# A change to a kernel

A Trainium2 kernel in Tile for eight cores. Each change is traced through the code before it is run; then its result is given, and at the end why.

## The inputs

The reference program's inputs, by name, type and shape, before any split over the cores:

~~~text
L0_attn_a_x: bfloat16 [8, 512, 256]
L0_attn_a_Win: bfloat16 [256, 512]
L0_attn_a_bin_: bfloat16 [512]
L0_attn_a_Bp: bfloat16 [512, 16]
L0_attn_a_Cp: bfloat16 [16, 512]
L0_attn_a_Dp: bfloat16 [512]
L0_attn_a_Wout: bfloat16 [512, 256]
L0_attn_a_bout: bfloat16 [256]
L0_attn_b_Wqkv: bfloat16 [768, 256]
L0_attn_b_Wout: bfloat16 [256, 256]
L0_ffn_router_w: bfloat16 [16, 256]
L0_ffn_bias: bfloat16 [16]
L0_ffn_gate_w: bfloat16 [16, 256, 256]
L0_ffn_up_w: bfloat16 [16, 256, 256]
L0_ffn_down_w: bfloat16 [16, 256, 256]
L0_ffn_sh_gate_w: bfloat16 [256, 512]
L0_ffn_sh_up_w: bfloat16 [256, 512]
L0_ffn_sh_down_w: bfloat16 [512, 256]
~~~

## The kernel

This version passes the check below.

~~~python
import ml_dtypes
import numpy as np
import concourse.bass as bass
import concourse.tile as tile
from concourse import mybir
from concourse.kernels.custom_comms.mesh import tile_mesh_allgather_device
F32 = mybir.dt.float32
BF16 = mybir.dt.bfloat16
I32 = mybir.dt.int32
ACT = mybir.ActivationFunctionType
ALU = mybir.AluOpType
AX = mybir.AxisListType
P = 128
NBLK = 4
D = 256
E = 16
H = 16
CAP = 64
def input_shard_spec():
    return {"L0_attn_a_x": (("core_a", "core_b", "hbm"), None, None)}
def kernel(tc, ins, outs):
    nc = tc.nc
    out = outs[0]
    from contextlib import ExitStack
    with ExitStack() as es:
        const = es.enter_context(tc.sbuf_pool(name="const", bufs=1))
        wts = es.enter_context(tc.sbuf_pool(name="wts", bufs=1))
        act = es.enter_context(tc.sbuf_pool(name="act", bufs=1))
        work = es.enter_context(tc.sbuf_pool(name="work", bufs=4))
        small = es.enter_context(tc.sbuf_pool(name="small", bufs=2))
        sp = es.enter_context(tc.sbuf_pool(name="sp", bufs=2))
        psU = es.enter_context(tc.psum_pool(name="psU", bufs=4))
        psB = es.enter_context(tc.psum_pool(name="psB", bufs=1))
        psC = es.enter_context(tc.psum_pool(name="psC", bufs=2))
        i = np.arange(P)
        ex = i[None, :] - i[:, None]
        tabs = [np.eye(P), ex >= 0, ex > 0]
        for dlt in range(4):
            n = ex + P * dlt
            tabs.append(np.where(n >= 0, 0.9 ** np.maximum(n, 0).astype(np.float64), 0.0))
        tabs.append(np.tile(np.arange(1, P + 1), (P, 1)))
        tabs.append((i[:, None] // 16 == np.arange(-8, 16)[None, :]).astype(np.float64))
        cbf_np = np.concatenate([t.astype(np.float64) for t in tabs], axis=1).astype(ml_dtypes.bfloat16)
        par = (i // 16) % 2
        beat_np = np.where(np.arange(4)[None, :] < np.arange(4)[:, None], -1e-37, 0.0).reshape(1, 16).repeat(P, 0)
        cf_np = np.concatenate(
            [
                np.stack([(par == 0) * 0.25, (par == 1) * 0.25], 1),
                beat_np,
            ],
            axis=1,
        ).astype(np.float32)
        cbf_d = nc.inline_tensor(cbf_np, name="cbf_tab")
        cf_d = nc.inline_tensor(cf_np, name="cf_tab")
        x0 = act.tile([P, NBLK, D], BF16, name="x0")
        xsrc = ins["L0_attn_a_x"][0].rearrange("(b p) d -> p b d", p=P)
        nc.sync.dma_start(out=x0[:, 0:2], in_=xsrc[:, 0:2])
        nc.sync.dma_start(out=x0[:, 2:4], in_=xsrc[:, 2:4])
        cbf = const.tile([P, 8 * P + 24], BF16, name="cbf")
        identt = const.tile([P, P], BF16, name="identt")
        nc.scalar.dma_start(out=identt[:], in_=cbf_d[:, 0:P])
        win = wts.tile([P, 2, 512], BF16, name="win")
        nc.scalar.dma_start(out=win[:], in_=ins["L0_attn_a_Win"][:, :].rearrange("(p k) f -> p k f", k=2))
        wouta = wts.tile([P, 4, D], BF16, name="wouta")
        nc.scalar.dma_start(out=wouta[:], in_=ins["L0_attn_a_Wout"][:, :].rearrange("(p k) f -> p k f", k=4))
        nc.scalar.dma_start(out=cbf[:, P:], in_=cbf_d[:, P:])
        cf = const.tile([P, cf_np.shape[1]], F32, name="cf")
        nc.scalar.dma_start(out=cf[:], in_=cf_d[:])
        ident = identt[:]
        tri = cbf[:, P : 2 * P]
        ustr = cbf[:, 2 * P : 3 * P]
        decay = cbf[:, 3 * P : 7 * P].rearrange("p (d t) -> p d t", t=P)
        iota1 = cbf[:, 7 * P : 8 * P]
        headsel2 = cbf[:, 8 * P :]
        headsel = headsel2[:, 8:16]
        pm = cf[:, 0:2]
        beat = cf[:, 2:18].rearrange("p (i j) -> p i j", i=4)
        mhalf_t = const.tile([P, 2], F32, name="mhalf_t")
        nc.vector.memset(mhalf_t[:], -0.5)
        mhalf = mhalf_t[:]
        onesrow = const.tile([1, P], BF16, name="onesrow")
        nc.vector.memset(onesrow[:], 1.0)
        onescol = const.tile([P, 1], BF16, name="onescol")
        nc.vector.memset(onescol[:], 1.0)
        warm = const.tile([P, 512], BF16, name="warm")
        nc.vector.memset(warm[:], 0.0)
        nc.scalar.activation(warm[0:1, 0:2], mhalf[0:1, :], ACT.Silu)
        bin_ = wts.tile([P, 4], BF16, name="bin_")
        nc.sync.dma_start(out=bin_[:], in_=ins["L0_attn_a_bin_"][:].rearrange("(p k) -> p k", k=4))
        cp = wts.tile([16, 512], BF16, name="cp")
        nc.sync.dma_start(out=cp[:], in_=ins["L0_attn_a_Cp"][:, :])
        bp = wts.tile([P, 4, 16], BF16, name="bp")
        nc.sync.dma_start(out=bp[:], in_=ins["L0_attn_a_Bp"][:, :].rearrange("(p k) j -> p k j", k=4))
        dp = wts.tile([P, 4], BF16, name="dp")
        nc.sync.dma_start(out=dp[:], in_=ins["L0_attn_a_Dp"][:].rearrange("(p k) -> p k", k=4))
        bout = wts.tile([1, D], BF16, name="bout")
        rw = wts.tile([E, D], BF16, name="rw")
        biasb = wts.tile([P, E], BF16, name="biasb")
        shg = wts.tile([P, 2, 512], BF16, name="shg")
        shu = wts.tile([P, 2, 512], BF16, name="shu")
        shd = wts.tile([P, 4, D], BF16, name="shd")
        wq = wts.tile([P, 6, D], BF16, name="wq")
        wo = wts.tile([P, 2, D], BF16, name="wo")
        nc.sync.dma_start(out=wq[:], in_=ins["L0_attn_b_Wqkv"][:, :].rearrange("(m p) d -> p m d", p=P))
        nc.sync.dma_start(out=wo[:], in_=ins["L0_attn_b_Wout"][:, :].rearrange("(m p) d -> p m d", p=P))
        nc.sync.dma_start(out=shg[:], in_=ins["L0_ffn_sh_gate_w"][:, :].rearrange("(p k) f -> p k f", k=2))
        nc.sync.dma_start(out=shu[:], in_=ins["L0_ffn_sh_up_w"][:, :].rearrange("(p k) f -> p k f", k=2))
        nc.sync.dma_start(out=shd[:], in_=ins["L0_ffn_sh_down_w"][:, :].rearrange("(p k) f -> p k f", k=4))
        gwa, uwa, dwa = [wts.tile([P, E, 2, D], BF16, name=nm) for nm in ("gate", "up", "down")]
        gw, uw, dw = [[t[:, e] for e in range(E)] for t in (gwa, uwa, dwa)]
        for j in range(E // 2):
            for w_, nm in ((gwa, "gate"), (uwa, "up"), (dwa, "down")):
                nc.sync.dma_start(
                    out=w_[:, 2 * j : 2 * j + 2], in_=ins[f"L0_ffn_{nm}_w"][2 * j : 2 * j + 2].rearrange("e (p k) f -> p e k f", k=2)
                )
        def transpose_to(dst, src_list):
            n = len(src_list)
            w = src_list[0].shape[0]
            pt = psC.tile([P, n * w], BF16, name="pt", tag="m")
            for i, s in enumerate(src_list):
                nc.tensor.transpose(pt[:, i * w : (i + 1) * w], s, ident[:w, :w])
            nc.scalar.copy(dst, pt[:])
        def ln_scale(xin, hf, keep=False):
            st = small.tile([P, 2, 6], F32, name="st")
            mv = small.tile([P, 2, 2], F32, name="mv")
            rs = small.tile([P, 2], F32, name="rs")
            for i in range(2):
                nc.vector.bn_stats(out=st[:, i], in_=xin[:, 2 * hf + i])
            for i in range(2):
                nc.vector.bn_aggr(out=mv[:, i], in_=st[:, i])
            nc.vector.tensor_scalar(out=rs[:], in0=mv[:, :, 1], scalar1=1e-5, scalar2=None, op0=ALU.add)
            nc.gpsimd.tensor_tensor(out=rs[:], in0=rs[:], in1=mhalf, op=ALU.pow)
            return mv, rs
        def ln_apply(xin, xnb, xnT, hf, mv, rs, split=True):
            ln_rows(xin, xnb, hf, mv, rs)
            ln_cols(xnb, xnT, hf, split)
        def ln_rows(xin, xnb, hf, mv, rs):
            for i in range(2):
                b = 2 * hf + i
                nc.vector.tensor_scalar(
                    out=xnb[:, b], in0=xin[:, b], scalar1=mv[:, i, 0:1], scalar2=rs[:, i : i + 1], op0=ALU.subtract, op1=ALU.mult
                )
        def ln_cols(xnb, xnT, hf, split=False):
            for i in range(2):
                b = 2 * hf + i
                pt = psC.tile([P, 2, P], BF16, name="pt", tag="m")
                for k in range(2):
                    nc.tensor.transpose(pt[:, k], xnb[:, b, k::2], ident)
                dst = xnT[:, :, b * P : (b + 1) * P]
                if i == 0 or not split:
                    nc.vector.tensor_copy(out=dst, in_=pt[:])
                else:
                    nc.scalar.copy(dst, pt[:])
        def layernorm_T(xin, xnb, xnT, hf):
            ln_apply(xin, xnb, xnT, hf, *ln_scale(xin, hf), split=False)
        def route_steps(xnT, blocks, mx, tiles):
            nb = len(blocks)
            lg = psC.tile([P, nb, E], F32, name="lg", tag="m")
            for i, b in enumerate(blocks):
                for k in range(2):
                    nc.tensor.matmul(
                        lg[:, i], lhsT=xnT[:, k, b * P : (b + 1) * P], rhs=rwt[:, k], start=(i == 0 and k == 0), stop=(i == nb - 1 and k == 1)
                    )
            yield
            v = nc.vector
            t = lambda n, *s, dt=F32: small.tile([P, *s], dt, name=f"{n}_{nb}", bufs=1)
            th = t("th", nb, E)
            nc.scalar.activation(th[:], lg[:], ACT.Tanh, scale=0.5)
            yield
            sc = t("sc", nb, E)
            v.tensor_scalar(out=sc[:], in0=th[:], scalar1=0.5, scalar2=0.5, op0=ALU.mult, op1=ALU.add)
            s = t("s", 4 * nb, 6)
            bias4 = biasb[:].rearrange("p (g j) -> p g j", j=4).unsqueeze(1)
            v.tensor_tensor(
                out=s[:, :, 0:4].rearrange("p (b g) j -> p b g j", b=nb), in0=sc[:].rearrange("p b (g j) -> p b g j", j=4),
                in1=bias4.to_broadcast([P, nb, 4, 4]), op=ALU.add,
            )
            v.tensor_copy(out=s[:, :, 4:6], in_=s[:, :, 0:2])
            s4 = s[:, :, 0:4]
            pr = t("pr", 4 * nb, 2, 4)
            v.tensor_tensor(out=pr[:, :, 0], in0=s4, in1=s[:, :, 1:5], op=ALU.add)
            v.tensor_tensor(out=pr[:, :, 1], in0=s4, in1=s[:, :, 2:6], op=ALU.add)
            gs = t("gs", nb, 4)
            v.tensor_reduce(
                out=gs[:].rearrange("p b g -> p (b g)"), in_=pr[:].rearrange("p q a j -> p q (a j)"), axis=AX.X, op=ALU.max
            )
            df = t("df", nb, 4, 4)
            v.tensor_tensor(
                out=df[:], in0=gs[:].unsqueeze(2).to_broadcast([P, nb, 4, 4]),
                in1=gs[:].unsqueeze(3).to_broadcast([P, nb, 4, 4]), op=ALU.subtract,
            )
            v.tensor_tensor(out=df[:], in0=df[:], in1=beat.unsqueeze(1).to_broadcast([P, nb, 4, 4]), op=ALU.is_gt)
            rk = t("rk", 4 * nb)
            v.tensor_reduce(out=rk[:].rearrange("p (b g) -> p b g", b=nb), in_=df[:], axis=AX.X, op=ALU.add)
            gm = t("gm", 4 * nb, dt=I32)
            v.tensor_scalar(out=gm[:], in0=rk[:], scalar1=1.5, scalar2=None, op0=ALU.is_lt)
            mk = t("mk", nb, E)
            nc.gpsimd.memset(mk[:], -1.0)
            v.copy_predicated(
                mk[:].rearrange("p b (g j) -> p (b g) j", j=4), gm[:].unsqueeze(2).to_broadcast([P, 4 * nb, 4]), s4
            )
            m8 = t("m8", nb, 8)
            v8 = t("v8", nb, 8)
            nc.gpsimd.memset(v8[:], 3e38)
            for i in range(nb):
                v.max(out=m8[:, i], in_=mk[:, i])
            v.tensor_copy(out=v8[:, :, 0:4], in_=m8[:, :, 0:4])
            rp = t("rp", nb, 24)
            pad = t("pad", nb, 24)
            nc.gpsimd.memset(pad[:, :, E:], 3e38)
            v.tensor_copy(out=pad[:, :, 0:E], in_=mk[:])
            for i in range(nb):
                v.match_replace(out=rp[:, i], in_to_replace=v8[:, i], in_values=pad[:, i], imm_value=-3e38)
            sgb = t("sgb", nb, E, dt=BF16)
            v.tensor_tensor(out=sgb[:], in0=rp[:, :, 0:E], in1=mk[:], op=ALU.not_equal)
            yield
            pq = psC.tile([P, nb, E], F32, name="pq", tag="m")
            nc.tensor.matmul(pq[:].rearrange("p b e -> p (b e)"), lhsT=ustr, rhs=sgb[:].rearrange("p b e -> p (b e)"), start=True, stop=True)
            q, cw = tiles
            v.scalar_tensor_tensor(out=q, in0=pq[:], scalar=1.0, in1=sgb[:], op0=ALU.add, op1=ALU.mult)
            tw = t("tw", nb, E)
            v.tensor_tensor(out=tw[:], in0=sgb[:], in1=sc[:], op=ALU.mult)
            den = t("den", nb, 1)
            v.tensor_reduce(out=den[:, :, 0], in_=tw[:], axis=AX.X, op=ALU.add)
            v.tensor_scalar(out=den[:], in0=den[:], scalar1=1e-20, scalar2=None, op0=ALU.add)
            rec = t("rec", nb, 1)
            v.reciprocal(rec[:], den[:])
            v.scalar_tensor_tensor(out=cw, in0=tw[:], scalar=1.25, in1=rec[:].to_broadcast([P, nb, E]), op0=ALU.mult, op1=ALU.mult)
            pn = psC.tile([1, nb * E], F32, name="pn", tag="m")
            nc.tensor.matmul(pn[:], lhsT=onescol[:], rhs=sgb[:].rearrange("p b e -> p (b e)"), start=True, stop=True)
            v.tensor_reduce(out=mx, in_=pn[:], axis=AX.X, op=ALU.max)
        def run(gen, n=10**6):
            for _ in range(n):
                if next(gen, "end") == "end":
                    return
        def route(*args):
            run(route_steps(*args))
        def load_flag(cnt, limit, nm):
            top = small.tile([1, 1], F32, name="top" + nm)
            nc.vector.tensor_reduce(out=top[:], in_=cnt, axis=AX.X, op=ALU.max)
            flag = small.tile([1, 1], I32, name="flag" + nm)
            nc.vector.tensor_scalar(out=flag[:], in0=top[:], scalar1=limit, scalar2=None, op0=ALU.is_gt)
            return flag
        def slot_tiles():
            return (
                    sp.tile([P, 2, E, CAP], BF16, name="pmat"), sp.tile([P, 2, E, CAP], BF16, name="pc"),
                    sp.tile([P, 2, E, 2, CAP], BF16, name="xg"), sp.tile([P, 2, 8, P], BF16, name="pct"),
                )
        def dispatch(xb, q, cw, tiles=None, groups=(0, 1)):
            tiles = tiles or slot_tiles()
            run(dispatch_steps(xb, q, cw, tiles, groups))
            return tiles
        def dispatch_steps(xb, q, cw, tiles, groups=(0, 1), both=True):
            pmat, pc, xg, pct = tiles
            for g in groups:
                es_ = slice(8 * g, 8 * g + 8)
                for i in range(2):
                    nc.vector.tensor_tensor(
                        out=pmat[:, i, es_], in0=iota1[:, 0:CAP].unsqueeze(1).to_broadcast([P, 8, CAP]),
                        in1=q[i][:, es_].unsqueeze(2).to_broadcast([P, 8, CAP]), op=ALU.is_equal,
                    )
                    nc.gpsimd.tensor_tensor(
                        out=pc[:, i, es_], in0=pmat[:, i, es_], in1=cw[i][:, es_].unsqueeze(2).to_broadcast([P, 8, CAP]), op=ALU.mult
                    )
                yield
                for i in range(2):
                    for k in range(2):
                        pg = psU.tile([P, 8, CAP], F32, name="pg", tag="up")
                        nc.tensor.matmul(
                            pg[:].rearrange("p e s -> p (e s)"), lhsT=xb[i][k],
                            rhs=pmat[:, i, es_].rearrange("p e s -> p (e s)"), start=True, stop=True,
                        )
                        dst = xg[:, k, es_, i]
                        if k == 0 or not both:
                            nc.scalar.copy(dst, pg[:])
                        else:
                            nc.vector.tensor_copy(out=dst, in_=pg[:])
                    yield
        def scatter_T(pc, pct, g):
            pt = psB.tile([P, 2, 4, P], BF16, name="pt", tag="py")
            for i in range(2):
                for j in range(4):
                    e = 8 * g + 2 * j
                    nc.tensor.transpose(pt[:, i, j], pc[:, i, e : e + 2].rearrange("p e s -> p (e s)"), ident)
            nc.scalar.copy(pct[:, :, 4 * g : 4 * g + 4], pt[:])
        def glu_tile(ps, hh, mode):
            g = ps[:, 0]
            sg_ = work.tile([P, D], BF16, name="sg_")
            if mode == "silu":
                nc.scalar.activation(sg_[:], g, ACT.Silu)
                nc.vector.scalar_tensor_tensor(out=hh, in0=sg_[:], scalar=2.0, in1=ps[:, 1], op0=ALU.mult, op1=ALU.mult)
                return
            th = work.tile([P, D], F32, name="th")
            nc.scalar.activation(th[:], g, ACT.Tanh, scale=0.5)
            if mode == "pool":
                gs_ = work.tile([P, D], BF16, name="gs_")
                nc.scalar.copy(gs_[:], g)
                nc.gpsimd.tensor_scalar(out=th[:], in0=th[:], scalar1=1.0, scalar2=None, op0=ALU.add)
                nc.gpsimd.tensor_tensor(out=sg_[:], in0=th[:], in1=gs_[:], op=ALU.mult)
            else:
                nc.vector.scalar_tensor_tensor(out=sg_[:], in0=th[:], scalar=1.0, in1=g, op0=ALU.add, op1=ALU.mult)
            nc.vector.tensor_tensor(out=hh, in0=sg_[:], in1=ps[:, 1], op=ALU.mult)
        def shared_gate(xnT, hf):
            tok = slice(hf * 256, hf * 256 + 256)
            parts = []
            for f in range(4):
                ps = psU.tile([P, 2, D], F32, name="ps", tag="up")
                for w in range(2):
                    for k in range(2):
                        nc.tensor.matmul(
                            ps[:, w], lhsT=(shg, shu)[w][:, k, f::4], rhs=xnT[:, k, tok],
                            start=(w == 0 and k == 0), stop=(w == 1 and k == 1),
                        )
                sg_ = work.tile([P, D], BF16, name="sg_")
                nc.scalar.activation(sg_[:], ps[:, 0], ACT.Silu)
                parts.append((ps, sg_))
            return parts
        def shared_mul(parts, hs=None):
            hs = hs or act.tile([P, 4, D], BF16, name="hsh", bufs=2)
            for f, (ps, sg_) in enumerate(parts):
                nc.vector.scalar_tensor_tensor(out=hs[:, f], in0=sg_[:], scalar=2.0, in1=ps[:, 1], op0=ALU.mult, op1=ALU.mult)
            return hs
        def shared_up(xnT, hf, hs=None):
            hs = hs or act.tile([P, 4, D], BF16, name="hsh", bufs=2)
            run(shared_steps(xnT, hf, hs))
            return hs
        def shared_steps(xnT, hf, hs):
            tok = slice(hf * 256, hf * 256 + 256)
            for f in range(4):
                ps = psU.tile([P, 2, D], F32, name="ps", tag="up")
                for w in range(2):
                    for k in range(2):
                        nc.tensor.matmul(
                            ps[:, w], lhsT=(shg, shu)[w][:, k, f::4], rhs=xnT[:, k, tok],
                            start=(w == 0 and k == 0), stop=(w == 1 and k == 1),
                        )
                glu_tile(ps, hs[:, f], "silu")
                yield
        def half(xnb, q, cw, hf):
            bs = (2 * hf, 2 * hf + 1)
            return [[xnb[:, b, k::2] for k in range(2)] for b in bs], [q[:, b] for b in bs], [cw[:, b] for b in bs]
        def experts(slots, hf, hs, mode, finish):
            first = [True]
            pmat, pc, xg, pct = slots
            if callable(hs):
                hs = hs()
            acc = psB.tile([P, 2, D], F32, name="acc", tag="acc")
            def add_to_acc(i, lhsT, rhs, last=False):
                nc.tensor.matmul(acc[:, i], lhsT=lhsT, rhs=rhs, start=first[0], stop=last)
                first[0] = False
            if hs is not None:
                for f in range(4):
                    for i in range(2):
                        add_to_acc(i, hs[:, f, i * P : (i + 1) * P], shd[:, f])
            hh_, ys = {}, {}
            def up(j):
                hh = work.tile([P, 2, 2, 2 * CAP], BF16, name="hh")
                for a in range(2):
                    e = 2 * j + a
                    ps = psU.tile([P, 2, 2, 2 * CAP], F32, name="ps", tag="up")
                    for w in range(2):
                        for f in range(2):
                            for k in range(2):
                                nc.tensor.matmul(
                                    ps[:, w, f], lhsT=(gw, uw)[w][e][:, k, f::2], rhs=xg[:, k, e].rearrange("p b s -> p (b s)"),
                                    start=(w == 0 and f == 0 and k == 0), stop=(w == 1 and f == 1 and k == 1),
                                )
                    glu_tile(ps[:].rearrange("p w f t -> p w (f t)"), hh[:, a].rearrange("p f t -> p (f t)"), mode)
                hh_[j] = hh
            def down(j):
                hh = hh_[j]
                py = psB.tile([P, 2, D], F32, name="py", tag="py")
                for i in range(2):
                    for f in range(2):
                        for a in range(2):
                            nc.tensor.matmul(
                                py[a * CAP : (a + 1) * CAP, i], lhsT=hh[:, a, f, i * CAP : (i + 1) * CAP], rhs=dw[2 * j + a][:, f],
                                start=(i == 0 and f == 0), stop=(i == 1 and f == 1),
                            )
                yy = work.tile([P, 2, D], BF16, name="yy")
                if j % 2 == 0:
                    nc.scalar.copy(yy[:], py[:])
                else:
                    nc.vector.tensor_copy(out=yy[:], in_=py[:])
                ys[j] = yy
            def comb(j):
                for i in range(2):
                    add_to_acc(i, pct[:, i, j], ys[j][:, i], last=(j == 7 and i == 1))
            up(0)
            yield
            up(1)
            scatter_T(pc, pct, 0)
            yield
            down(0)
            for j in range(2, 10):
                if j < 8:
                    up(j)
                yield
                if j == 4:
                    scatter_T(pc, pct, 1)
                if j - 1 < 8:
                    down(j - 1)
                comb(j - 2)
                yield
            finish(acc)
        xnb0 = act.tile([P, NBLK, D], BF16, name="xnb0", tag="xnb", bufs=3)
        xnT0 = act.tile([P, 2, 512], BF16, name="xnT0", tag="xnT", bufs=3)
        xiT = act.tile([P, 4, 512], BF16, name="xiT", tag="xq")
        zz = act.tile([P, NBLK, D], BF16, name="zz", tag="zk")
        xr = act.tile([P, NBLK, D], F32, name="xr")
        xnb1 = act.tile([P, NBLK, D], BF16, name="xnbm1", tag="xnb", bufs=3)
        xnT1 = act.tile([P, 2, 512], BF16, name="xnTm1", tag="xnT", bufs=3)
        cpt = wts.tile([P, 4, 16], BF16, name="cpt")
        gi = wts.tile([P, 4], F32, name="gi")
        wg = wts.tile([P, 4, D], BF16, name="wg")
        wd = wts.tile([P, 4, D], BF16, name="wd")
        rwt = wts.tile([P, 2, E], BF16, name="rwt")
        def inner(hf, chunks=(0, 1)):
            tok = slice(hf * 256, hf * 256 + 256)
            for c2 in chunks:
                ps = psU.tile([P, 2, D], F32, name="ps", tag="up")
                for c in range(2):
                    for k in range(2):
                        nc.tensor.matmul(ps[:, c], lhsT=win[:, k, 2 * c2 + c :: 4], rhs=xnT0[:, k, tok], start=(c == 0 and k == 0), stop=(c == 1 and k == 1))
                for c in range(2):
                    cc = 2 * c2 + c
                    nc.scalar.activation(xiT[:, cc, tok], ps[:, c], ACT.Silu, bias=bin_[:, cc : cc + 1])
        def decay_in(hf):
            pz = psU.tile([P, 2, D], F32, name="pz", tag="up")
            for i in range(2):
                b = 2 * hf + i
                for c in range(4):
                    nc.tensor.matmul(pz[:, i], lhsT=xiT[:, c, b * P : (b + 1) * P], rhs=wg[:, c], start=(i == 0 and c == 0), stop=(i == 1 and c == 3))
            nc.vector.tensor_copy(out=zz[:, 2 * hf : 2 * hf + 2], in_=pz[:])
        def decay_out(hf):
            pa = psB.tile([P, 2, D], F32, name="acc", tag="acc")
            for i in range(2):
                b = 2 * hf + i
                for c in range(4):
                    nc.tensor.matmul(pa[:, i], lhsT=xiT[:, c, b * P : (b + 1) * P], rhs=wd[:, c], start=(i == 0 and c == 0), stop=False)
                nc.tensor.matmul(pa[:, i], lhsT=onesrow[:], rhs=bout[:], start=False, stop=False)
            for i in range(2):
                b = 2 * hf + i
                for kb in range(b + 1):
                    nc.tensor.matmul(pa[:, i], lhsT=decay[:, b - kb], rhs=zz[:, kb], start=False, stop=(i == 1 and kb == b))
            nc.vector.tensor_tensor(out=xr[:, 2 * hf : 2 * hf + 2], in0=pa[:], in1=x0[:, 2 * hf : 2 * hf + 2], op=ALU.add)
        vv = act.tile([P, NBLK, H, 17], BF16, name="vv")
        wqT = wts.tile([P, 2, 768], BF16, name="wqT")
        woT = wts.tile([P, 2, D], BF16, name="woT")
        def attn_weights():
            src = [(wq, m, wqT) for m in range(6)] + [(wo, m, woT) for m in range(2)]
            for g, tag in ((0, "acc"), (1, "py")):
                pt = psB.tile([P, 4, 2, P], BF16, name="ptw", tag=tag)
                for j in range(4):
                    w_, m, _ = src[4 * g + j]
                    for k in range(2):
                        piece = w_[:, m, k::2] if w_ is wq else w_[:, m, k * P : (k + 1) * P]
                        nc.tensor.transpose(pt[:, j, k], piece, ident)
                view = lambda t, n: t.rearrange("p k (j c) -> p j k c", j=n)
                if g == 0:
                    nc.scalar.copy(view(wqT[:, :, 0:512], 4), pt[:])
                else:
                    nc.scalar.copy(view(wqT[:, :, 512:768], 2), pt[:, 0:2])
                    nc.scalar.copy(view(woT[:], 2), pt[:, 2:4])
        EN = mybir.EngineType
        startup = tc.manual_schedule(engines={EN.PE, EN.DVE, EN.Activation, EN.Pool})
        startup.__enter__()
        l0 = ln_scale(x0, 0)
        l1 = ln_scale(x0, 1)
        nc.gpsimd.dma_start(out=bout[:], in_=ins["L0_attn_a_bout"][:].rearrange("(o d) -> o d", o=1))
        nc.gpsimd.dma_start(out=rw[:], in_=ins["L0_ffn_router_w"][:, :])
        nc.gpsimd.dma_start(
            out=biasb[:], in_=ins["L0_ffn_bias"][:].rearrange("(o d) -> o d", o=1).to_broadcast([P, E])
        )
        nc.gpsimd.memset(vv[:, :, :, 16:17], 1.0)
        ln_apply(x0, xnb0, xnT0, 0, *l0)
        ln_rows(x0, xnb0, 1, *l1)
        inner(0, (0,))
        ln_cols(xnb0, xnT0, 1)
        inner(0, (1,))
        transpose_to(cpt[:].rearrange("p k j -> p (k j)"), [cp[:, k::4] for k in range(4)])
        gp = small.tile([P, 4, 16], F32, name="gp")
        nc.vector.tensor_tensor(out=gp[:], in0=bp[:], in1=cpt[:], op=ALU.mult)
        nc.vector.tensor_reduce(out=gi[:], in_=gp[:], axis=AX.X, op=ALU.add)
        for k in range(4):
            nc.vector.tensor_scalar(out=wg[:, k], in0=wouta[:, k], scalar1=gi[:, k : k + 1], scalar2=None, op0=ALU.mult)
        for k in range(4):
            nc.vector.tensor_scalar(out=wd[:, k], in0=wouta[:, k], scalar1=dp[:, k : k + 1], scalar2=None, op0=ALU.mult)
        inner(1)
        decay_in(0)
        transpose_to(rwt[:].rearrange("p k e -> p (k e)"), [rw[:, k::2] for k in range(2)])
        decay_out(0)
        l0 = ln_scale(xr, 0)
        decay_in(1)
        ln_rows(xr, xnb1, 0, *l0)
        decay_out(1)
        ln_cols(xnb1, xnT1, 0, True)
        l1 = ln_scale(xr, 1)
        sh10 = shared_gate(xnT1, 0)
        nc.vector.tensor_scalar(out=shd[:], in0=shd[:], scalar1=0.5, scalar2=None, op0=ALU.mult)
        ln_apply(xr, xnb1, xnT1, 1, *l1, split=False)
        startup.__exit__(None, None, None)
        mx1 = act.tile([1, 1], F32, name="mx1")
        mx2 = act.tile([1, 2], F32, name="mx2")
        q1 = act.tile([P, NBLK, E], BF16, name="q1")
        c1 = act.tile([P, NBLK, E], BF16, name="c1")
        q2 = act.tile([P, NBLK, E], BF16, name="q2")
        c2 = act.tile([P, NBLK, E], BF16, name="c2")
        xb2 = act.tile([P, NBLK, D], F32, name="xb2")
        with tc.manual_schedule(engines={EN.PE, EN.Activation}):
            r1 = route_steps(xnT1, (0, 1, 2, 3), mx1[:], (q1[:], c1[:]))
            run(r1, 2)
            attn_weights()
            run(r1)
        hs10 = shared_mul(sh10)
        xnbb = act.tile([P, NBLK, D], BF16, name="xnbb", tag="xnb", bufs=3)
        xnTb = act.tile([P, 2, 512], BF16, name="xnTb", tag="xnT", bufs=3)
        kT = act.tile([P, 2, 512], BF16, name="kT", tag="zk")
        qT = act.tile([P, 2, 2, 512], BF16, name="qT", tag="xq")
        norms = act.tile([16, 2, 2], F32, name="norms")
        def qkv(hf):
            layernorm_T(xr, xnbb, xnTb, hf)
            nc.gpsimd.tensor_copy(out=xb2[:, 2 * hf : 2 * hf + 2], in_=xr[:, 2 * hf : 2 * hf + 2])
            yield
            tok = slice(hf * 256, hf * 256 + 256)
            sqs = []
            for m in range(2):
                pq = psC.tile([P, 2, D], F32, name="pq", tag="m")
                for w in range(2):
                    for k in range(2):
                        nc.tensor.matmul(
                            pq[:, w], lhsT=wqT[:, k, w * 256 + m * P : w * 256 + (m + 1) * P], rhs=xnTb[:, k, tok],
                            start=(w == 0 and k == 0), stop=(w == 1 and k == 1),
                        )
                for par in range(2):
                    nc.vector.tensor_scalar(out=qT[:, par, m, tok], in0=pq[:, 0], scalar1=pm[:, par : par + 1], scalar2=None, op0=ALU.mult)
                if hf:
                    nc.scalar.copy(kT[:, m, tok], pq[:, 1])
                else:
                    nc.vector.tensor_copy(out=kT[:, m, tok], in_=pq[:, 1])
                sq = work.tile([P, 2, D], BF16, name="sq", bufs=2)
                nc.scalar.activation(sq[:], pq[:], ACT.Square)
                sqs.append(sq)
            pv = psC.tile([P, 2, D], F32, name="pv", tag="m")
            for i in range(2):
                b = 2 * hf + i
                for k in range(2):
                    nc.tensor.matmul(
                        pv[:, i], lhsT=xnTb[:, k, b * P : (b + 1) * P], rhs=wqT[:, k, 512:768], start=(i == 0 and k == 0), stop=(i == 1 and k == 1)
                    )
            nc.vector.tensor_copy(
                out=vv[:, 2 * hf : 2 * hf + 2, :, 0:16], in_=pv[:].rearrange("p b (h d) -> p b h d", h=H)
            )
            pn = psC.tile([16, 2, D], F32, name="pn", tag="m")
            for m in range(2):
                nc.tensor.matmul(
                    pn[:].rearrange("p w t -> p (w t)"), lhsT=headsel2[:, 8 - 8 * m : 24 - 8 * m], rhs=sqs[m][:].rearrange("p w t -> p (w t)"),
                    start=(m == 0), stop=(m == 1),
                )
            nc.vector.tensor_reduce(out=norms[:, hf], in_=pn[:], axis=AX.X, op=ALU.max)
        def score_flag(res):
            nm = small.tile([16, 2], F32, name="nm")
            nc.vector.tensor_tensor(out=nm[:], in0=norms[:, 0], in1=norms[:, 1], op=ALU.max)
            bd = small.tile([16, 1], BF16, name="bd")
            nc.vector.tensor_tensor(out=bd[:], in0=nm[:, 0:1], in1=nm[:, 1:2], op=ALU.mult)
            yield
            yield
            bt = psC.tile([1, 16], BF16, name="bt", tag="m")
            nc.tensor.transpose(bt[:], bd[:], ident[:16, :16])
            res.append(load_flag(bt[:], SAFE, "s"))
        SAFE = (10.0 / 0.25) ** 2 * 0.9
        po_of, left, done, back = {}, {}, set(), []
        def att_tiles(hf):
            for qb in (2 * hf, 2 * hf + 1):
                nk = qb + 1
                n = 4 // nk if nk < 3 else 1
                rows = [[h for h in range(H) if (h % 8) // 2 == r] for r in range(4)]
                for rr in (0, 2):
                    for c in range(0, 4, n):
                        yield qb, nk, n, [rows[rr][c : c + n], rows[rr + 1][c : c + n]]
        def att_scores(qb, nk, n, banks):
            qs = slice(qb * P, (qb + 1) * P)
            ps = [psU.tile([P, 512], F32, name="ps", tag="up") for _ in range(2)]
            w = n * nk * P
            for c in range(n):
                for kb in range(nk):
                    for j in range(2):
                        h = banks[j][c]
                        m, r, pr_ = h // 8, (h % 8) // 2 * 32, h % 2
                        o = (c * nk + kb) * P
                        nc.tensor.matmul(
                            ps[j][:, o : o + P], lhsT=kT[r : r + 32, m, kb * P : (kb + 1) * P], rhs=qT[r : r + 32, pr_, m, qs],
                            start=(c == 0 and kb == 0), stop=(c == n - 1 and kb == nk - 1),
                        )
            out_ = []
            for j in range(2):
                pp = work.tile([P, 512], BF16, name="pp", bufs=10)
                nc.scalar.activation(pp[:, :w], ps[j][:, :w], ACT.Exp)
                p4 = pp[:, :w].rearrange("p (c k q) -> p c k q", c=n, k=nk)
                dg = p4[:, :, nk - 1]
                eng = nc.vector if n > 1 or j == 0 or qb == 3 else nc.gpsimd
                eng.tensor_tensor(out=dg, in0=dg, in1=tri.unsqueeze(1).to_broadcast([P, n, P]), op=ALU.mult)
                out_.append(p4)
            return out_
        def att_av(qb, nk, n, banks, p4):
            if qb not in po_of:
                po_of[qb] = psB.tile([P, H, 17], F32, name="po", tag=("py", "acc")[qb % 2])
                left[qb] = H
            po = po_of[qb]
            for j in range(2):
                for c in range(n):
                    h = banks[j][c]
                    for kb in range(nk):
                        nc.tensor.matmul(
                            po[:, h], lhsT=p4[j][:, c, kb], rhs=vv[:, kb, h],
                            start=(left[qb] == H and kb == 0), stop=(left[qb] == 1 and kb == nk - 1),
                        )
                    left[qb] -= 1
            if left[qb] == 0:
                back.append(att_out(qb, po))
        def att_out(qb, po):
            rc = small.tile([P, H, 1], F32, name="rc")
            nc.vector.reciprocal(rc[:], po[:, :, 16:17])
            on = work.tile([P, H, 16], BF16, name="on")
            nc.vector.tensor_tensor(out=on[:], in0=po[:, :, 0:16], in1=rc[:].to_broadcast([P, H, 16]), op=ALU.mult)
            yield
            yield from project_steps(qb, on[:].rearrange("p h d -> p (h d)"), xr)
            done.add(qb)
        def project(*args):
            run(project_steps(*args))
        def project_steps(qb, onf, xin):
            pt = psC.tile([P, 2, P], BF16, name="pt", tag="m")
            for k in range(2):
                nc.tensor.transpose(pt[:, k], onf[:, k * P : (k + 1) * P], ident)
            oT = work.tile([P, 2, P], BF16, name="oT")
            nc.vector.tensor_copy(out=oT[:], in_=pt[:])
            yield
            pr = psC.tile([P, D], F32, name="pr", tag="m")
            for k in range(2):
                nc.tensor.matmul(pr[:], lhsT=oT[:, k], rhs=woT[:, k], start=(k == 0), stop=(k == 1))
            nc.vector.tensor_tensor(out=xr[:, qb], in0=pr[:], in1=xin[:, qb], op=ALU.add)
        def attention_clipped():
            ona = act.tile([P, NBLK, D], BF16, name="ona", tag="xnb", bufs=3)
            qs = act.tile([P, 2, 512], BF16, name="qs", tag="xnT", bufs=3)
            nc.vector.tensor_tensor(out=qs[:], in0=qT[:, 0], in1=qT[:, 1], op=ALU.add)
            sel = small.tile([P, 8], F32, name="sel", bufs=1)
            nc.vector.tensor_copy(out=sel[:], in_=headsel)
            with tc.For_i(0, 2, 1) as m, tc.For_i(0, 8, 1) as h:
                chunk = lambda t: t[:, bass.ds(m, 1)].rearrange("p o t -> p (o t)")
                qh = act.tile([P, 512], BF16, name="qh")
                nc.vector.tensor_scalar(out=qh[:], in0=chunk(qs), scalar1=sel[:, bass.ds(h, 1)], scalar2=None, op0=ALU.mult)
                for qb in range(NBLK):
                    nk = qb + 1
                    w = nk * P
                    ps = psU.tile([P, 512], F32, name="ps2", tag="up")
                    nc.tensor.matmul(ps[:, :w], lhsT=qh[:, qb * P : w], rhs=chunk(kT)[:, :w], start=True, stop=True)
                    sc_ = work.tile([P, 512], F32, name="sc_", bufs=1)
                    nc.vector.tensor_scalar(out=sc_[:, :w], in0=ps[:, :w], scalar1=-10.0, scalar2=10.0, op0=ALU.max, op1=ALU.min)
                    dg = sc_[:, qb * P : w]
                    nc.vector.scalar_tensor_tensor(out=dg, in0=ustr, scalar=-1e9, in1=dg, op0=ALU.mult, op1=ALU.add)
                    top = small.tile([P, 1], F32, name="top")
                    nc.vector.tensor_reduce(out=top[:], in_=sc_[:, :w], axis=AX.X, op=ALU.max, negate=True)
                    pp = work.tile([P, 512], BF16, name="pp", bufs=10)
                    nc.scalar.activation(pp[:, :w], sc_[:, :w], ACT.Exp, bias=top[:])
                    pt = psB.tile([P, 4, P], BF16, name="ppt", tag="py")
                    for kb in range(nk):
                        nc.tensor.transpose(pt[:, kb], pp[:, kb * P : (kb + 1) * P], ident)
                    pT = work.tile([P, 512], BF16, name="pp", bufs=10)
                    nc.vector.tensor_copy(out=pT[:, :w], in_=pt[:, :nk].rearrange("p k q -> p (k q)"))
                    po = psC.tile([P, 17], F32, name="po2", tag="m")
                    for kb in range(nk):
                        nc.tensor.matmul(
                            po[:], lhsT=pT[:, kb * P : (kb + 1) * P], rhs=vv[:, kb, bass.ds(m * 8 + h, 1)].rearrange("p o d -> p (o d)"),
                            start=(kb == 0), stop=(kb == nk - 1),
                        )
                    rc = small.tile([P, 1], F32, name="rc2")
                    nc.vector.reciprocal(rc[:], po[:, 16:17])
                    nc.vector.tensor_scalar(
                        out=ona[:, qb, bass.ds(m * P + h * 16, 16)], in0=po[:, 0:16], scalar1=rc[:], scalar2=None, op0=ALU.mult
                    )
            for qb in range(NBLK):
                project(qb, ona[:, qb], xb2)
        def overflow_fix(flag, xnT, q, cw):
            rv = nc.values_load(flag[0:1, 0:1], min_val=0, max_val=1)
            with tc.If(rv > 0):
                cm = small.tile([P, NBLK, E], F32, name="cm", bufs=1)
                nc.vector.scalar_tensor_tensor(out=cm[:], in0=q[:], scalar=CAP + 0.5, in1=cw[:], op0=ALU.is_gt, op1=ALU.mult)
                with tc.For_i(0, E, 1) as e:
                    wt = lambda t, k: t[:, bass.ds(e, 1), k].rearrange("p o f -> p (o f)")
                    hh = work.tile([P, 2, 512], BF16, name="hh2", bufs=1)
                    for f in range(2):
                        pg, pu = [psU.tile([P, 512], F32, name="ps2", tag="up") for _ in range(2)]
                        for ps, t in ((pg, gwa), (pu, uwa)):
                            for k in range(2):
                                nc.tensor.matmul(ps[:], lhsT=wt(t, k)[:, f::2], rhs=xnT[:, k], start=(k == 0), stop=(k == 1))
                        sg_ = work.tile([P, 512], BF16, name="pp", bufs=10)
                        nc.scalar.activation(sg_[:], pg[:], ACT.Silu)
                        nc.vector.scalar_tensor_tensor(out=hh[:, f], in0=sg_[:], scalar=2.0, in1=pu[:], op0=ALU.mult, op1=ALU.mult)
                    for b in range(NBLK):
                        py = psC.tile([P, D], F32, name="py2", tag="m")
                        for f in range(2):
                            nc.tensor.matmul(py[:], lhsT=hh[:, f, b * P : (b + 1) * P], rhs=wt(dwa, f), start=(f == 0), stop=(f == 1))
                        nc.vector.scalar_tensor_tensor(
                            out=xr[:, b], in0=py[:], scalar=cm[:, b, bass.ds(e, 1)], in1=xr[:, b], op0=ALU.mult, op1=ALU.add
                        )
        def attention(hf):
            yield from qkv(hf)
            yield
            pend = []
            for job in att_tiles(hf):
                pend.append((*job, att_scores(*job)))
                yield
                if len(pend) > 3:
                    att_av(*pend.pop(0))
            while pend:
                att_av(*pend.pop(0))
                yield
        def finish1(hf):
            def f(acc):
                nc.vector.tensor_tensor(out=xr[:, 2 * hf : 2 * hf + 2], in0=acc[:], in1=xr[:, 2 * hf : 2 * hf + 2], op=ALU.add)
            return f
        def finish2(hf):
            def f(acc):
                for pieces in ([(0, 2)] if hf == 0 else [(0, 1), (1, 2)]):
                    lo, hi = pieces
                    n = hi - lo
                    b = 2 * hf + lo
                    y = act.tile([P, n, D], BF16, name=f"y{b}")
                    nc.vector.tensor_tensor(out=y[:], in0=acc[:, lo:hi], in1=xr[:, b : b + n], op=ALU.add)
                    every = act.tile([P, 8, n * D], BF16, name=f"every{b}")
                    tile_mesh_allgather_device(
                        tc, every[:], y[:].rearrange("p b d -> p (b d)"), "R p f -> S p R f", replica_groups=[list(range(8))], stream=b
                    )
                    if n == 1:
                        nc.sync.dma_start(out=out[:, b * P : (b + 1) * P, :].rearrange("r p d -> p r d"), in_=every[:])
                        continue
                    for r in range(8):
                        nc.sync.dma_start(
                            out=out[r, hf * 256 : hf * 256 + 256, :].rearrange("(b p) d -> p b d", p=P),
                            in_=every[:, r].rearrange("p (b d) -> p b d", b=2),
                        )
            return f
        def halves(t, hf=None):
            return [t[:, i] for i in range(2)] if hf is None else [t[:, 2 * hf + i] for i in range(2)]
        phase = tc.manual_schedule(engines={EN.Activation})
        hs11 = shared_up(xnT1, 1)
        phase.__enter__()
        d10 = dispatch(*half(xnb1, q1, c1, 0), groups=(0,))
        e10 = experts(d10, 0, hs10, "silu", finish1(0))
        run(e10, 2)
        dispatch(*half(xnb1, q1, c1, 0), d10, groups=(1,))
        flag1 = load_flag(mx1[:], CAP + 0.5, "1")
        run(e10, 14)
        d11 = dispatch(*half(xnb1, q1, c1, 1), groups=(0,))
        run(e10)
        overflow_fix(flag1, xnT1, q1, c1)
        e11 = experts(d11, 1, hs11, "silu", finish1(1))
        b0, b1 = attention(0), attention(1)
        run(e11, 2)
        dispatch(*half(xnb1, q1, c1, 1), d11, groups=(1,))
        run(e11, 6)
        run(b0, 2)
        run(e11)
        run(b1, 1)
        run(b0, 5)
        run(b1, 1)
        run(b0)
        flags = []
        xnb2 = act.tile([P, NBLK, D], BF16, name="xnbm2", tag="xnb", bufs=3)
        xnT2 = act.tile([P, 2, 512], BF16, name="xnTm2", tag="xnT", bufs=3)
        r20, r21 = [(q2[:, 2 * hf : 2 * hf + 2], c2[:, 2 * hf : 2 * hf + 2]) for hf in range(2)]
        d20 = slot_tiles()
        def prepare2():
            while not {0, 1} <= done:
                yield
            sc_ = ln_scale(xr, 0)
            ln_rows(xr, xnb2, 0, *sc_)
            for _ in range(5):
                yield
            ln_cols(xnb2, xnT2, 0)
            yield
            rt = route_steps(xnT2, (0, 1), mx2[:, 0:1], r20)
            run(rt, 2)
            yield
            run(rt, 1)
            for _ in range(5):
                yield
            run(rt)
            yield
            yield from dispatch_steps(*half(xnb2, q2, c2, 0), d20, groups=(0,), both=False)
        def step():
            for g in list(back):
                if next(g, "end") == "end":
                    back.remove(g)
        with tc.manual_schedule(engines={EN.PE}):
            back += [score_flag(flags), prepare2()]
            for _ in range(16):
                run(b1, 1)
                step()
            hs20 = act.tile([P, 4, D], BF16, name="hsh", bufs=2)
            sh20 = shared_steps(xnT2, 0, hs20)
            for _ in range(4):
                run(sh20, 1)
                run(b1, 1)
                step()
            while back:
                step()
        rv = nc.values_load(flags[0][0:1, 0:1], min_val=0, max_val=1)
        with tc.If(rv > 0):
            attention_clipped()
            layernorm_T(xr, xnb2, xnT2, 0)
            route(xnT2, (0, 1), mx2[:, 0:1], r20)
            dispatch(*half(xnb2, q2, c2, 0), d20, groups=(0,))
            shared_up(xnT2, 0, hs20)
        e20 = experts(d20, 0, hs20, "silu", finish2(0))
        run(e20, 2)
        dispatch(*half(xnb2, q2, c2, 0), d20, groups=(1,))
        run(e20, 1)
        layernorm_T(xr, xnb2, xnT2, 1)
        run(e20, 2)
        route(xnT2, (2, 3), mx2[:, 1:2], r21)
        flag2 = load_flag(mx2[:], CAP + 0.5, "2")
        run(e20, 4)
        hs21 = shared_up(xnT2, 1)
        run(e20, 6)
        d21 = dispatch(*half(xnb2, q2, c2, 1), groups=(0,))
        run(e20, 2)
        overflow_fix(flag2, xnT2, q2, c2)
        run(e20)
        e21 = experts(d21, 1, hs21, "silu", finish2(1))
        run(e21, 2)
        dispatch(*half(xnb2, q2, c2, 1), d21, groups=(1,))
        run(e21)
        phase.__exit__(None, None, None)
~~~

## The check

Each version is built for the chip and then run in the instruction-level simulator with its race detector on. The run must end, and the outputs must be finite and agree with the reference within bounds. A version can fail by a data race, a semaphore race, a deadlock, NaN or inf, wrong values, a read of memory that it has not written, or a refusal by the build. The simulator fills memory that was never written with NaN and refuses most reads of bytes that still belong to an earlier tile. Tile gives a tile its slot at its first write; tiles of one tag take their slots in the order in which the code first writes them, while other ready work may be reordered; a deadlock over slots is found when the kernel is built. The race detector takes semaphore waits and drains, with what follows from them, as order. Queue order serves between TensorE's matmuls and transposes, except in the row-tile case below; on another engine it does not order a compute instruction's write after an earlier compute instruction's read, whatever the distance. It also counts as data races, when nothing orders them, two engines on one PSUM bank and 32-partition quadrant, reads included; two matmuls from different row tiles of one tiling mode into one bank and quadrant; and two Pool instructions in which different Q7 cores both read or both write the same 16 partitions, the cores being counted from each operand's start partition. A wait on an engine's compute instruction covers its earlier compute instructions. Most reads of SBUF or PSUM bytes last written under another tensor's name are refused, padding included.

## Change 1, to the kernel above

~~~diff
--- before.py
+++ after.py
@@ -84,7 +84,7 @@
         nc.vector.memset(onescol[:], 1.0)
         warm = const.tile([P, 512], BF16, name="warm")
         nc.vector.memset(warm[:], 0.0)
-        nc.scalar.activation(warm[0:1, 0:2], mhalf[0:1, :], ACT.Silu)
+        nc.scalar.activation(const.tile([1, 2], F32, name="tabl")[:], mhalf[0:1, :], ACT.Silu)
         bin_ = wts.tile([P, 4], BF16, name="bin_")
         nc.sync.dma_start(out=bin_[:], in_=ins["L0_attn_a_bin_"][:].rearrange("(p k) -> p k", k=4))
         cp = wts.tile([16, 512], BF16, name="cp")
@@ -218,6 +218,7 @@
             nc.tensor.matmul(pq[:].rearrange("p b e -> p (b e)"), lhsT=ustr, rhs=sgb[:].rearrange("p b e -> p (b e)"), start=True, stop=True)
             q, cw = tiles
             v.scalar_tensor_tensor(out=q, in0=pq[:], scalar=1.0, in1=sgb[:], op0=ALU.add, op1=ALU.mult)
+            yield
             tw = t("tw", nb, E)
             v.tensor_tensor(out=tw[:], in0=sgb[:], in1=sc[:], op=ALU.mult)
             den = t("den", nb, 1)
@@ -229,6 +230,10 @@
             pn = psC.tile([1, nb * E], F32, name="pn", tag="m")
             nc.tensor.matmul(pn[:], lhsT=onescol[:], rhs=sgb[:].rearrange("p b e -> p (b e)"), start=True, stop=True)
             v.tensor_reduce(out=mx, in_=pn[:], axis=AX.X, op=ALU.max)
+        def warm_up(n):
+            pw = psU.tile([P, 512], F32, name="pw", tag="up")
+            for _ in range(n):
+                nc.tensor.matmul(pw[:], lhsT=warm[:, 0:P], rhs=warm[:], start=True, stop=True)
         def run(gen, n=10**6):
             for _ in range(n):
                 if next(gen, "end") == "end":
@@ -255,10 +260,13 @@
             for g in groups:
                 es_ = slice(8 * g, 8 * g + 8)
                 for i in range(2):
+                    if i:
+                        yield
                     nc.vector.tensor_tensor(
                         out=pmat[:, i, es_], in0=iota1[:, 0:CAP].unsqueeze(1).to_broadcast([P, 8, CAP]),
                         in1=q[i][:, es_].unsqueeze(2).to_broadcast([P, 8, CAP]), op=ALU.is_equal,
                     )
+                for i in range(2):
                     nc.gpsimd.tensor_tensor(
                         out=pc[:, i, es_], in0=pmat[:, i, es_], in1=cw[i][:, es_].unsqueeze(2).to_broadcast([P, 8, CAP]), op=ALU.mult
                     )
@@ -320,11 +328,11 @@
             for f, (ps, sg_) in enumerate(parts):
                 nc.vector.scalar_tensor_tensor(out=hs[:, f], in0=sg_[:], scalar=2.0, in1=ps[:, 1], op0=ALU.mult, op1=ALU.mult)
             return hs
-        def shared_up(xnT, hf, hs=None):
+        def shared_up(xnT, hf, hs=None, pool=False):
             hs = hs or act.tile([P, 4, D], BF16, name="hsh", bufs=2)
-            run(shared_steps(xnT, hf, hs))
+            run(shared_steps(xnT, hf, hs, pool))
             return hs
-        def shared_steps(xnT, hf, hs):
+        def shared_steps(xnT, hf, hs, pool=False):
             tok = slice(hf * 256, hf * 256 + 256)
             for f in range(4):
                 ps = psU.tile([P, 2, D], F32, name="ps", tag="up")
@@ -334,7 +342,14 @@
                             ps[:, w], lhsT=(shg, shu)[w][:, k, f::4], rhs=xnT[:, k, tok],
                             start=(w == 0 and k == 0), stop=(w == 1 and k == 1),
                         )
-                glu_tile(ps, hs[:, f], "silu")
+                if pool:
+                    sg_ = work.tile([P, D], BF16, name="sg_")
+                    nc.scalar.activation(sg_[:], ps[:, 0], ACT.Silu)
+                    up_ = work.tile([P, D], BF16, name="up_")
+                    nc.scalar.activation(up_[:], ps[:, 1], ACT.Copy, scale=2.0)
+                    nc.gpsimd.tensor_tensor(out=hs[:, f], in0=sg_[:], in1=up_[:], op=ALU.mult)
+                else:
+                    glu_tile(ps, hs[:, f], "silu")
                 yield
         def half(xnb, q, cw, hf):
             bs = (2 * hf, 2 * hf + 1)
@@ -465,6 +480,7 @@
         EN = mybir.EngineType
         startup = tc.manual_schedule(engines={EN.PE, EN.DVE, EN.Activation, EN.Pool})
         startup.__enter__()
+        warm_up(12)
         l0 = ln_scale(x0, 0)
         l1 = ln_scale(x0, 1)
         nc.gpsimd.dma_start(out=bout[:], in_=ins["L0_attn_a_bout"][:].rearrange("(o d) -> o d", o=1))
@@ -511,7 +527,7 @@
             r1 = route_steps(xnT1, (0, 1, 2, 3), mx1[:], (q1[:], c1[:]))
             run(r1, 2)
             attn_weights()
-            run(r1)
+            run(r1, 2)
         hs10 = shared_mul(sh10)
         xnbb = act.tile([P, NBLK, D], BF16, name="xnbb", tag="xnb", bufs=3)
         xnTb = act.tile([P, 2, 512], BF16, name="xnTb", tag="xnT", bufs=3)
@@ -743,9 +759,13 @@
         def halves(t, hf=None):
             return [t[:, i] for i in range(2)] if hf is None else [t[:, 2 * hf + i] for i in range(2)]
         phase = tc.manual_schedule(engines={EN.Activation})
-        hs11 = shared_up(xnT1, 1)
+        hs11 = shared_up(xnT1, 1, pool=True)
         phase.__enter__()
-        d10 = dispatch(*half(xnb1, q1, c1, 0), groups=(0,))
+        d10 = slot_tiles()
+        ds = dispatch_steps(*half(xnb1, q1, c1, 0), d10, groups=(0,))
+        run(ds, 1)
+        run(r1)
+        run(ds)
         e10 = experts(d10, 0, hs10, "silu", finish1(0))
         run(e10, 2)
         dispatch(*half(xnb1, q1, c1, 0), d10, groups=(1,))
@@ -785,9 +805,11 @@
             run(rt, 1)
             for _ in range(5):
                 yield
+            run(rt, 1)
+            ds = dispatch_steps(*half(xnb2, q2, c2, 0), d20, groups=(0,), both=False)
+            run(ds, 1)
             run(rt)
-            yield
-            yield from dispatch_steps(*half(xnb2, q2, c2, 0), d20, groups=(0,), both=False)
+            yield from ds
         def step():
             for g in list(back):
                 if next(g, "end") == "end":
~~~

### Trace

1. The hunks in order.
 - The table-load activation writes a new const tile `tabl` [1,2] F32 instead of `warm[0:1, 0:2]`.
 - `route_steps` gains a yield after `q`.
 - `warm_up` is new. It makes a psU tile `pw` (tag "up") and n matmuls on `warm`.
 - `dispatch_steps` gains a yield between the two `pmat` writes, and the two `pc` writes move after both.
 - `shared_up`/`shared_steps` gain `pool`, with a new work tile `up_`, an ACT Copy and a Pool multiply.
 - `warm_up(12)` opens the startup section.
 - `run(r1)` becomes `run(r1, 2)`.
 - `hs11` uses `pool=True`.
 - `d10` is built by hand, with `run(r1)` between its steps.
 - `prepare2` interleaves `rt` and `ds` in the same way.

2. `tabl`: does anything read it? Nothing does. The activation reads `mhalf[0:1, :]`, which a memset filled. `warm` is now written only by `nc.vector.memset(warm[:], 0.0)`, all [128,512], so the matmuls read defined zeros. This closes.

3. `warm_up(12)`: `lhsT=warm[:, 0:P]` is [128,128] and `rhs` is [128,512]. The output is 512 fp32 per partition, which is 2 KiB, one bank. PSUM holds psU 4, psB "acc" and "py" 2, and psC "m" 2, so 8 banks. `pw` is one more rotation of tag "up", not one more slot. All twelve writers are TensorE with the same full row tile, so queue order serves. `start=True` overwrites each time. The slot frees after the twelfth matmul, with no reader. The fifth "up" tile takes it later, and PE is in program order there. This closes.

4. `r1`: which part runs where? The yields now fall after `lg`, after `th`, after `sgb` and after `q`. `run(r1, 2)` stops after `th`. Then come `attn_weights()` and a second `run(r1, 2)`, which passes `sgb` and stops after `scalar_tensor_tensor(out=q, ...)`. `tw`, `cw`, `pn` and `mx` remain. Could a tile they need be overwritten meanwhile? `sgb` and `sc` carry the names `sgb_4` and `sc_4`. Only the nb=4 route uses them, so bufs=1 is safe. `pn` takes a psC "m" slot, and no psC tile is created between the two halves: `shared_mul`, `shared_up` and the first dispatch step use none. This closes.

5. `d10`: is `c1` written before `pc` reads it? `run(ds, 1)` writes `pmat[:, 0, 0:8]` from `q1` and stops at `if i: yield`. `run(r1)` writes `cw` (`c1`) and `mx1`. `run(ds)` writes `pmat[:, 1, 0:8]`, then both `pc`, then the gathers. `load_flag(mx1[:])` comes later. The second-group call passes through `dispatch`, whose `run` ignores yields. This closes on `run(r1)` standing before `run(ds)`.

6. `prepare2`: `run(rt, 2)` reaches `th`, `run(rt, 1)` reaches `sgb`, and the later `run(rt, 1)` reaches `q2`. `run(ds, 1)` writes pmat for i=0, `run(rt)` writes `c2` and `mx2`, and `yield from ds` does the rest. The generator gives one step fewer than before, and `while back: step()` exhausts it. `pq` is read before the pause, so neither psC slot is held across it. This closes.

7. The Pool form of `shared_steps`: ACT reads `ps[:, 0]` and `ps[:, 1]` from one PSUM bank after the matmuls. The copy writes 2·up to `up_` in SBUF as bf16. Pool multiplies `sg_` by `up_`, both SBUF, so the rule that GpSimd cannot touch PSUM (the Trainium skill's PSUM page) is kept. The Pool operands all start at partition 0 over 128 partitions, so each core stays on its own 16. The factor 2.0 matches the `shd` scale of 0.5. `sg_` has four slots; the four from `shared_gate` are released by `shared_mul`, which comes before. Values and order close.

8. Space: `up_` is a new tag in `work`, whose pool has bufs=4. Each is 256 bf16 = 512 B, so 2048 B are added per partition, and `tabl` adds 32 padded. Is the total near the limit? All pools stay open in one ExitStack, so the tags add up. Tile pads each SBUF tile to 32 B per partition.
 - const: 2112+256+96+32+256+32+1024+32 = 3840.
 - wts: the small and early ones (`win` to `biasb`) 6368; `shg`, `shu`, `shd` 6144; `wq`, `wo` 4096; expert weights 49152; `cpt`, `gi`, `wg`, `wd`, `rwt` 4320; `wqT`, `woT` 4096. Sum 74176.
 - act: `x0` 2048; xnb 6144; xnT 6144; xq 4096; zk 2048; `xr` 4096; `vv` 2176; `mx1`, `mx2` 64; q and c tables 512; `xb2` 4096; hsh 4096; `norms` 32; `qh` 1024; y tiles 2048; every tiles 16384. Sum 55008.
 - work: sg_ 2048; hh 4096; yy 4096; sq 2048; pp 10240; on 2048; oT 2048; sc_ 2048; hh2 2048; up_ 2048. Sum 32768.
 - small: general tiles 1824, route nb=4 3584, route nb=2 1824. Sum 7232.
 - sp: (4096+4096+8192+4096)·2 = 40960.
 
 The total is 213984 B.

9. The limit: the Trainium skill's SBUF page gives 224 KiB active per partition, less 16 KiB of DMA-descriptor scratch, about 208 KiB = 212992 B. The new total is 992 B over. The old total is 213984 − 2080 = 211904, which is 1088 B under, so the count agrees with a passing kernel. Is any counted tile never made? `th` and `gs_` of `glu_tile` were left out, since every mode is "silu". `qh`, `sc_`, `hh2` and `cm` sit in `tc.If` bodies, which are traced at build, so they count. Without any padding the sum falls to about 212986, just 6 B under the limit, so the result rests on the padding. Any SBUF use inside `tile_mesh_allgather_device` is left out and could only add.

10. Weighing: the ordering changes close on the code. The riskiest new reads, `c1` by `pc` and `warm` by the matmuls, close on `run(r1)` and the memset. The one open fault is the four `up_` slots, which carry the padded sum past 208 KiB. That would be met while the kernel is built, before anything runs. The margin is under 1 KiB and "about 208" is not exact, so doubt remains. The forecast is a refusal by the build for lack of SBUF space.

Verdict before the run: the build refuses it (chance of passing: 40 in 100).

### Result

The version was refused by the build.

~~~text
ValueError: Not enough space for pool "sp" with 40 kb per partition, max_allocated=0 in MemoryType.SB. There was 38.875 kb per partition left
Pool allocated at kernel.py:40
~~~

## Trying a fix

Steps 8 and 9 found it. Pool "sp" is refused: it needs 40 kb, 38.875 kb is left, so 1152 B are missing where step 9 counted 992. The four `up_` slots added 2048 B; sharing the equal-sized "on" slots removes them and keeps four, while two own slots would save only 1024 B.

~~~diff
--- before.py
+++ after.py
@@ -346,5 +346,5 @@
                     sg_ = work.tile([P, D], BF16, name="sg_")
                     nc.scalar.activation(sg_[:], ps[:, 0], ACT.Silu)
-                    up_ = work.tile([P, D], BF16, name="up_")
+                    up_ = work.tile([P, D], BF16, name="up_", tag="on")
                     nc.scalar.activation(up_[:], ps[:, 1], ACT.Copy, scale=2.0)
                     nc.gpsimd.tensor_tensor(out=hs[:, f], in0=sg_[:], in1=up_[:], op=ALU.mult)
~~~

Both tiles take 512 B, so the tag "on" does not grow and "sp" finds 40.875 kb, 896 B to spare. The four `up_` tiles are written before any `on` tile, and each is released by its own Pool multiply, which waits for nothing later, so no cycle over slots appears. The build stopped before scheduling, so a fault in the split `route_steps` or `dispatch_steps` could still be hidden; their order closes on the code. Chance of passing: 85 in 100.

The patched version passed the check.

The pass confirms that the pools fit and that the split route and dispatch steps hold in the check; the patched version was not run on a chip. The patch cures the overflow and keeps the whole change. It gives up separate slots for `up_`: a later `on` tile waits for the Pool multiply that frees its slot. One own slot would also fit by the count, untested.

## Why change 1 failed

The rule comes from the language: tiles of one tag share `bufs` slots sized to the largest of them, and each new tag reserves its own. `up_` had no tag, so its name became a new one in `work`, whose pool has `bufs=4`. Before the change `work` had no such tag and `const` no `tabl`; about 928 B per partition were then spare, which is what let "sp" fit.

On a chip. The build refuses this version, so no program exists and nothing reaches a chip.

The trace in hindsight. The forecast was right, by the right cause. Steps 8 and 9 decided it: the four `up_` slots outgrow the spare space. Step 9 is false in "The new total is 992 B over": the message gives 1152 B. The old total was therefore about 928 B under, not "1088 B under". Step 10's "The margin is under 1 KiB" is false for the same reason. Step 9's "the result rests on the padding" is not borne out: its count differs from the message by 160 B, which is more than its unpadded margin of 6 B. Its 208 KiB limit was an approximate figure, and the message does not print the limit. Space used by `tile_mesh_allgather_device` was left out. The ordering changes of steps 4 to 7 are in the patched version too, which settles them for the check.

To carry over. When a change adds a tile under a new tag (its name, where no tag is given) in a kernel whose SBUF is nearly full, multiply its padded size by its `bufs` and compare the product with the spare bytes; a new tag is a new set of slots.
